# Setup phase: reordering the adapter transposes and the cross product across TensorE, ScalarE and VectorE, with PSUM bank reassignment and a new split of the W3 gathers

A Trainium2 kernel in raw Bass, reviewed for correctness before it was run.

## The reference

~~~python
import numpy as np
import jax
import jax.numpy as jnp
def _softmax(x, axis=-1):
    return jax.nn.softmax(x, axis=axis)
def _gelu(x):
    return jax.nn.gelu(x, approximate=True)
def _silu(x):
    return jax.nn.silu(x)
def _sigmoid(x):
    return jax.nn.sigmoid(x)
def _layernorm(x, axis=-1, eps=1e-05):
    m = jnp.mean(x, axis=axis, keepdims=True)
    v = jnp.var(x, axis=axis, keepdims=True)
    return (x - m) / jnp.sqrt(v + eps)
def _scatter_add(tgt, idx, src, axis=0):
    return tgt.at[idx].add(src)
def _segment_sum(src, seg, n):
    return jax.ops.segment_sum(src, seg, n)
kernel_name = 'mk_cond_resid_d4_seqx_r4_8ca259'
def setup_inputs(seed: int=0):
    np.random.seed(seed)
    _w = jnp.asarray
    def _rec_inputs():
        import jax
        import jax.numpy as jnp
        _rk = jax.random.key(seed)
        x = -0.000125 + 0.9999 * jax.random.normal(jax.random.fold_in(_rk, 1), (64, 64, 512), jnp.float32)
        _lenS = 64 - jax.random.randint(jax.random.fold_in(_rk, 7), (64,), 0, max(1, 64 // 4) + 1, jnp.int32)
        _lenS2 = 64 - jax.random.randint(jax.random.fold_in(_rk, 8), (64,), 0, max(1, 64 // 4) + 1, jnp.int32)
        itok_B_0_3 = jax.random.randint(jax.random.fold_in(_rk, 11), (64,), 0, 4, jnp.int32)
        itok_B_0_6 = jax.random.randint(jax.random.fold_in(_rk, 12), (64,), 0, 7, jnp.int32)
        itok_B_0_7 = jax.random.randint(jax.random.fold_in(_rk, 13), (64,), 0, 8, jnp.int32)
        itok_B_1_198 = jax.random.randint(jax.random.fold_in(_rk, 14), (64,), 1, 199, jnp.int32)
        return (x, itok_B_0_3, itok_B_0_6, itok_B_0_7, itok_B_1_198)
    x, itok_B_0_3, itok_B_0_6, itok_B_0_7, itok_B_1_198 = _rec_inputs()
    def _L0_cond_setup():
        import jax, jax.numpy as jnp
        import numpy as np
        B, S, D_IN, D_OUT, R, E = (8, 512, 512, 512, 16, 4)
        key = jax.random.key(seed)
        ks = jax.random.split(key, 7)
        x = jax.random.normal(ks[0], (B, S, D_IN), dtype=jnp.float32)
        W_base = jax.random.normal(ks[1], (D_OUT, D_IN), dtype=jnp.float32) * 0.02
        Wt = jax.random.normal(ks[2], (D_IN, D_IN), dtype=jnp.float32) * 0.02
        A = jax.random.normal(ks[3], (E, R, D_IN), dtype=jnp.float32) * 0.02
        B_w = jax.random.normal(ks[4], (E, D_OUT, R), dtype=jnp.float32) * 0.02
        Wp = jax.random.normal(ks[5], (D_OUT, D_OUT), dtype=jnp.float32) * 0.02
        scaling = jnp.ones((E,), dtype=jnp.float32)
        adapter_idx = jax.random.randint(ks[6], (B,), 0, E)
        return {'x': x, 'W_base': W_base, 'Wt': Wt, 'A': A, 'B_w': B_w, 'Wp': Wp, 'scaling': scaling, 'adapter_idx': adapter_idx}
    _L0_cond_all = _L0_cond_setup()
    _L0_cond_in = {k: v for k, v in _L0_cond_all.items() if k in ('W_base', 'Wt', 'A', 'B_w', 'Wp', 'scaling')}
    del _L0_cond_all
    def _L1_cond_setup():
        import jax, jax.numpy as jnp
        import numpy as np
        B, T, D_IN, D_OUT = (16, 512, 512, 512)
        N_ADAPTERS, RANK = (8, 16)
        key = jax.random.key(seed)
        k_x, k_w, k_a, k_b, k_s, k_idx = jax.random.split(key, 6)
        x = jax.random.normal(k_x, (B, T, D_IN), dtype=jnp.float32)
        W = jax.random.normal(k_w, (D_OUT, D_IN), dtype=jnp.float32) * (1.0 / np.sqrt(D_IN))
        A = jax.random.normal(k_a, (N_ADAPTERS, RANK, D_IN), dtype=jnp.float32) * 0.02
        Bm = jax.random.normal(k_b, (N_ADAPTERS, D_OUT, RANK), dtype=jnp.float32) * 0.02
        scalings = jnp.ones((N_ADAPTERS,), dtype=jnp.float32)
        adapter_idx = jax.random.randint(k_idx, (B,), 0, N_ADAPTERS, dtype=jnp.int32)
        return {'x': x, 'W': W, 'A': A, 'Bm': Bm, 'scalings': scalings, 'adapter_idx': adapter_idx}
    _L1_cond_all = _L1_cond_setup()
    _L1_cond_in = {k: v for k, v in _L1_cond_all.items() if k in ('W', 'A', 'Bm', 'scalings')}
    del _L1_cond_all
    def _L2_cond_setup():
        import jax, jax.numpy as jnp
        import numpy as np
        B, C, D, T, N_SUBJECTS = (128, 64, 64, 512, 8)
        key = jax.random.key(seed)
        kx, ks, kw = jax.random.split(key, 3)
        x = jax.random.normal(kx, (B, C, T), dtype=jnp.float32)
        subjects = jax.random.randint(ks, (B,), 0, N_SUBJECTS, dtype=jnp.int64)
        weights = jax.random.normal(kw, (N_SUBJECTS, C, D), dtype=jnp.float32) * (1.0 / C ** 0.5)
        return {'x': x, 'subjects': subjects, 'weights': weights}
    _L2_cond_all = _L2_cond_setup()
    _L2_cond_in = {k: v for k, v in _L2_cond_all.items() if k in ('weights',)}
    del _L2_cond_all
    def _L3_cond_setup():
        import jax, jax.numpy as jnp
        import numpy as np
        B, C, T = (128, 64, 512)
        S, D = (200, 64)
        key = jax.random.key(seed)
        k1, k2, k3 = jax.random.split(key, 3)
        x = jax.random.normal(k1, (B, C, T), dtype=jnp.float32)
        conditions = jax.random.randint(k2, (B,), 0, S, dtype=jnp.int64)
        weights = jax.random.normal(k3, (S, C, D), dtype=jnp.float32) / jnp.sqrt(jnp.float32(C))
        return {'x': x, 'conditions': conditions, 'weights': weights}
    _L3_cond_all = _L3_cond_setup()
    _L3_cond_in = {k: v for k, v in _L3_cond_all.items() if k in ('weights',)}
    del _L3_cond_all
    return {'x': x, 'itok_B_0_3': itok_B_0_3, 'itok_B_0_6': itok_B_0_6, 'itok_B_0_7': itok_B_0_7, 'itok_B_1_198': itok_B_1_198, 'L0_cond_W_base': _L0_cond_in['W_base'], 'L0_cond_Wt': _L0_cond_in['Wt'], 'L0_cond_A': _L0_cond_in['A'], 'L0_cond_B_w': _L0_cond_in['B_w'], 'L0_cond_Wp': _L0_cond_in['Wp'], 'L0_cond_scaling': _L0_cond_in['scaling'], 'L1_cond_W': _L1_cond_in['W'], 'L1_cond_A': _L1_cond_in['A'], 'L1_cond_Bm': _L1_cond_in['Bm'], 'L1_cond_scalings': _L1_cond_in['scalings'], 'L2_cond_weights': _L2_cond_in['weights'], 'L3_cond_weights': _L3_cond_in['weights']}
def reference(x, itok_B_0_3, itok_B_0_6, itok_B_0_7, itok_B_1_198, L0_cond_W_base, L0_cond_Wt, L0_cond_A, L0_cond_B_w, L0_cond_Wp, L0_cond_scaling, L1_cond_W, L1_cond_A, L1_cond_Bm, L1_cond_scalings, L2_cond_weights, L3_cond_weights):
    import jax
    import jax.numpy as jnp
    def _L0_cond_ref(x, W_base, Wt, A, B_w, Wp, scaling, adapter_idx):
        import jax, jax.numpy as jnp
        import numpy as np
        B, S, D_IN, D_OUT, R, E = (8, 512, 512, 512, 16, 4)
        base = jnp.einsum('bsi,oi->bso', x, W_base)
        h = jnp.einsum('bsi,ji->bsj', x, Wt)
        Ab = A[adapter_idx]
        Bb = B_w[adapter_idx]
        sc = scaling[adapter_idx]
        z = jnp.einsum('bsj,brj->bsr', h, Ab)
        l = jnp.einsum('bsr,bor->bso', z, Bb)
        lora_out = jnp.einsum('bso,po->bsp', l, Wp) * sc[:, None, None]
        return base + lora_out
    def _L1_cond_ref(x, W, A, Bm, scalings, adapter_idx):
        import jax, jax.numpy as jnp
        import numpy as np
        B, T, D_IN, D_OUT = (16, 512, 512, 512)
        N_ADAPTERS, RANK = (8, 16)
        H = jnp.einsum('btd,od->bto', x, W)
        A_b = A[adapter_idx]
        B_b = Bm[adapter_idx]
        s_b = scalings[adapter_idx]
        xa = jnp.einsum('btd,brd->btr', x, A_b)
        delta = jnp.einsum('btr,bor->bto', xa, B_b)
        delta = jax.lax.stop_gradient(delta * s_b[:, None, None])
        return H + delta
    def _L2_cond_ref(x, subjects, weights):
        import jax, jax.numpy as jnp
        import numpy as np
        B, C, D, T, N_SUBJECTS = (128, 64, 64, 512, 8)
        w = weights[subjects]
        out = jnp.einsum('bct,bcd->bdt', x, w)
        return out
    def _L3_cond_ref(x, conditions, weights):
        import jax, jax.numpy as jnp
        import numpy as np
        B, C, T = (128, 64, 512)
        S, D = (200, 64)
        w = weights[conditions]
        return jnp.einsum('bct,bcd->bdt', x, w)
    x = x + _L0_cond_ref(x, L0_cond_W_base, L0_cond_Wt, L0_cond_A, L0_cond_B_w, L0_cond_Wp, L0_cond_scaling, itok_B_0_3)
    x = x + _L1_cond_ref(x, L1_cond_W, L1_cond_A, L1_cond_Bm, L1_cond_scalings, itok_B_0_6)
    x = x + _L2_cond_ref(x, itok_B_0_7, L2_cond_weights)
    x = x + _L3_cond_ref(x, itok_B_1_198, L3_cond_weights)
    return x
_drawn_inputs = setup_inputs
def setup_inputs(seed=0):
    import zlib
    import numpy as np
    out = dict(_drawn_inputs(seed))
    spreads = {'L0_cond_scaling': (1.0, 0.6), 'L1_cond_scalings': (1.0, 0.6)}
    factors = {'L0_cond_Wt': 8.0,
     'L0_cond_A': 8.0,
     'L0_cond_B_w': 8.0,
     'L0_cond_Wp': 8.0,
     'L0_cond_W_base': 5.857}
    for name, (base, spread) in spreads.items():
        noise = np.random.default_rng([zlib.crc32(name.encode()), seed]).standard_normal(out[name].shape)
        drawn = base * np.exp(spread * noise) if base else spread * noise
        out[name] = jnp.asarray(drawn.astype(out[name].dtype))
    for name, factor in factors.items():
        out[name] = (out[name] * factor).astype(out[name].dtype)
    return out
~~~

## The kernel before

This version passed the check below.

Parts that the change does not touch are left out, as marked.

~~~python
from contextlib import ExitStack
import concourse.bass as bass
from concourse import mybir
ALU = mybir.AluOpType
ACT = mybir.ActivationFunctionType
F32 = mybir.dt.float32
F32R = mybir.dt.float32r
I32 = mybir.dt.int32
PART = 128
BATCH = 64
SEQ = 64
D = 512
RANK = 16
E0 = 4
E1 = 8
E2 = 8
E3 = 200
KC = D // PART
PAIRS = BATCH * SEQ // PART
QUAD = 4
QUADS = PAIRS // QUAD
EARLY_W3 = 26
R0 = E0 * RANK
R1 = E1 * RANK
T0_ROWS = E1 * R0
ZR = 4 * RANK
def p_slot(i):
    return QUAD * (i & 1)
def wait(eng, sem, value):
    if not isinstance(value, int) or value > 0:
        eng.wait_ge(sem, value)
def build(nc, x, e0_ids, e1_ids, e2_ids, e3_ids, w_base, w_t, a0, b0, w_p, s0, w1, a1, b1, s1, w2, w3, out):
    ctx = ExitStack()
    with ctx:
        def sb(name, shape, dt=F32, of=ctx):
            return of.enter_context(nc.sbuf_tensor(name, shape, dt))
        def sem(name):
            return ctx.enter_context(nc.semaphore(name))
        v_table = nc.dram_tensor("v_table", [T0_ROWS + R1, 2 * D], F32, kind="Internal").ap()
        ident = sb("ident", [PART, PART])
        ident2 = sb("ident2", [PART, SEQ])
        owner = sb("owner", [PART, E1])
        ids = sb("ids", [PART, 4, BATCH], I32)
        code_part = sb("code_part", [1, 3, BATCH], I32)
        ef_code = sb("ef_code", [1, PAIRS], I32)
        g_code = sb("g_code", [1, QUADS], I32)
        lane = sb("lane", [PART, PAIRS], I32)
        lane64 = sb("lane64", [PART, PAIRS], I32)
        w3_rows = sb("w3_rows", [PART, PAIRS], I32)
        first = ExitStack()
        w1_sb = sb("w1_sb", [PART, KC, D], of=first)
        wp_sb = sb("wp_sb", [PART, KC, D], of=first)
        first.close()
        g01 = sb("g01", [PART, 2, KC, D], F32R)
        second = ExitStack()
        wb_sb = sb("wb_sb", [PART, KC, D], of=second)
        wt_sb = sb("wt_sb", [PART, KC, D], of=second)
        second.close()
        xh = [sb(f"xh{n}", [PART, D], F32R) for n in range(2)]
        xl = [sb(f"xl{n}", [PART, D], F32R) for n in range(2)]
        y_rest = [sb(f"y_rest{n}", [PART, D]) for n in range(2)]
        u_sel = [sb(f"u_sel{n}", [PART, 2, KC, ZR], F32R) for n in range(2)]
        third = ExitStack()
        wpT = sb("wpT", [PART, 2, KC, D], F32R, of=third)
        third.close()
        t0_parts = sb("t0_parts", [PART, E1 // 2, 2, D], F32R, of=third)
# ... lines 67 to 72 left out
        g1 = sb("g1", [PART, 2, KC, D], F32R)
        a0_sb = sb("a0_sb", [R0, D])
        a1_sb = sb("a1_sb", [PART, D])
        b0_sb = sb("b0_sb", [PART, E0, KC, RANK])
        b1_sb = sb("b1_sb", [PART, E1, KC, RANK])
# ... lines 78 to 82 left out
        b1_by = sb("b1_by", [PART, KC, E1, RANK])
        a0T = sb("a0T", [PART, 2, KC, R0], F32R)
        a1T = sb("a1T", [PART, 2, KC, R1], F32R)
        v0 = sb("v0", [R0, D])
        v0T = sb("v0T", [PART, 2, KC, 2, R0], F32R)
        u0T = sb("u0T", [R0, D])
        gu1T = sb("gu1T", [PART, D])
        v1 = sb("v1", [PART, D])
        v1_parts = sb("v1_parts", [PART, 2, D], F32R)
        cross_all = sb("cross_all", [PART, E1, R0])
        cross = sb("cross", [PART, 2, E1, R0], F32R)
        v0g1 = sb("v0g1", [PART, D])
        t0_sum = sb("t0_sum", [PART, 2, D])
        u_tab = sb("u_tab", [PART, 2, KC, E0 + E1, RANK], F32R)
        w2T = sb("w2T", [PART, E2, SEQ])
        w3_all = sb("w3_all", [PART, PAIRS, SEQ])
        p_mix = sb("p_mix", [PART, 2 * QUAD, 2, PART], F32R)
        w2_diag = [sb(f"w2_diag{u}", [PART, PART]) for u in range(QUAD)]
        x_raw = sb("x_raw", [PART, QUAD, D])
        z = [sb(f"z{n}", [PART, PART], F32R) for n in range(2)]
        v_sel = [sb(f"v_sel{u}", [PART, 2, D], F32R) for u in range(QUAD)]
        y_ps = [ctx.enter_context(nc.psum_tensor(f"y_ps{n}", [PART, 2 * D], F32)) for n in range(2)]
        o_ps = [ctx.enter_context(nc.psum_tensor(f"o_ps{n}", [PART, D], F32)) for n in range(2)]
        z_ps = ctx.enter_context(nc.psum_tensor("z_ps", [PART, D], F32))
        p_ps = ctx.enter_context(nc.psum_tensor("p_ps", [PART, D], F32))
        bank = [y_ps[0][:, 0:D], y_ps[0][:, D:], y_ps[1][:, 0:D], y_ps[1][:, D:],
                o_ps[0][:, :], o_ps[1][:, :], z_ps[:, :], p_ps[:, :]]
        ones_set = sem("ones_set")
        ident_set = sem("ident_set")
        ident2_set = sem("ident2_set")
        zero_set = sem("zero_set")
        ids_in, e3_in = sem("ids_in"), sem("e3_in")
        a1_in, w1_in, wb_in = sem("a1_in"), sem("w1_in"), sem("wb_in")
        a0_in, wt_in = sem("a0_in"), sem("wt_in")
        wp_in = [sem(f"wp_in{h}") for h in range(2)]
        b0_in, b1_in, w2_in = sem("b0_in"), sem("b1_in"), sem("w2_in")
        w3_in = [sem(f"w3_in{n}") for n in range(3)]
        w1_plus, wb_plus = sem("w1_plus"), sem("wb_plus")
        b_scaled = sem("b_scaled")
        w3_plus = sem("w3_plus")
        setup_ps = sem("setup_ps")
        setup_act = sem("setup_act")
        setup_dve = sem("setup_dve")
        table_out = sem("table_out")
        iota_set, code_step, code_set, rows_set = sem("iota_set"), sem("code_step"), sem("code_set"), sem("rows_set")
        w2_placed = sem("w2_placed")
        p_done, ph_set, pl_set = sem("p_done"), sem("ph_set"), sem("pl_set")
        x_in = [sem(f"x_in{h}") for h in range(2)]
        xh_set, xl_set = sem("xh_set"), sem("xl_set")
        y_done, yh_set, yl_set = sem("y_done"), sem("yh_set"), sem("yl_set")
        rest_set = sem("rest_set")
        u_placed = sem("u_placed")
        z_done, zh_set, zl_set = sem("z_done"), sem("zh_set"), sem("zl_set")
        v_in = [sem(f"v_in{u}") for u in range(QUAD)]
        v_twice = sem("v_twice")
        o_done, o_set = sem("o_done"), sem("o_set")
        o_out = [sem(f"o_out{h}") for h in range(2)]
        x_rows = x.rearrange("(n b) s d -> n (b s) d", b=2).rearrange("n p d -> p n d")
        out_rows = out.rearrange("(n b) s d -> n (b s) d", b=2).rearrange("n p d -> p n d")
        w3_flat = w3.rearrange("e c d -> (e c) d")
        ORDER = {"wpT_0": 0, "wpT_1": 1, "wpT_2": 2, "wpT_3": 3, "v0": 4, "g1_0": 5, "g1_1": 6, "g1_2": 7,
                 "g1_3": 0, "a1T": 1, "v0T": 2, "w2T": 3, "a0T": 4, "cross": 5, "v1": 0, "v0g1": 6, "gu1T": 7,
                  "g01_0": 1, "t0_0": 2, "t0_1": 3, "t0_2": 4, "t0_3": 5, "gu1": 6, "u0T": 7,
                 "g01_1": 0, "u0": 1, "g01_2": 2, "g01_3": 3}
        ACT_STEPS = ["wpT_0", "b0_high", "wpT_1", "wpT_2", "wpT_3", "v0", "g1_0", "g1_1", "g1_2", "g1_3",
                     "a1T", "v0T", "a0T", "wb_high_0", "wb_high_1", "cross_high", "v1", "v1_high",
                     "wt_high", "v0g1", "gu1T", "g01_0", "t0_0_high", "t0_1_high", "t0_2_high", "t0_3_high",
                     "gu1", "u0T", "g01_1", "u0", "g01_2", "g01_3"]
        DVE_STEPS = ["wpT_0", "wpT_1", "wpT_2", "wpT_3", "b0_low", "g1_0", "g1_1", "g1_2", "g1_3", "v0T",
                     "a1T", "wb_low_0", "wb_low_1", "cross", "cross_low", "w2T_0", "w2T", "v1_low", "a0T",
                     "wt_low", "g01_0", "t0_0", "t0_1", "t0_0_low", "t0_2", "t0_1_low", "t0_3", "t0_2_low",
                     "t0_3_low", "gu1", "g01_1", "u0", "g01_2", "g01_3"]
        ACT_DONE = {name: n + 1 for n, name in enumerate(ACT_STEPS)}
        DVE_DONE = {name: n + 1 for n, name in enumerate(DVE_STEPS)}
        place = {name: n for n, name in enumerate(ORDER)}
        def bank_of(name):
            return bank[ORDER[name]]
        block = ctx.enter_context(nc.Block())
        @block.sync
        def _(sp):
            wp_rows = w_p.rearrange("(c p) d -> p c d", p=PART)
            sp.dma_start(wp_sb[:, 0:2, :], wp_rows[:, 0:2, :]).then_inc(wp_in[0], 16)
            sp.dma_start(ids[:, 3, :], e3_ids.partition_broadcast(PART)).then_inc(e3_in, 16)
            sp.dma_start(wp_sb[:, 2:4, :], wp_rows[:, 2:4, :]).then_inc(wp_in[1], 16)
            sp.dma_start(b0_sb[:, :, :, :], b0.rearrange("e (p s) r -> p e s r", s=KC)).then_inc(b0_in, 16)
            sp.dma_start(s0_sb[:, :], s0.partition_broadcast(PART)).then_inc(b0_in, 16)
            sp.dma_start(w1_sb[:, :, :], w1.rearrange("(c p) d -> p c d", p=PART)).then_inc(w1_in, 16)
            for n, t in enumerate((e0_ids, e1_ids, e2_ids)):
                sp.dma_start(ids[:, n, :], t.partition_broadcast(PART)).then_inc(ids_in, 16)
            sp.dma_start(a1_sb[:, :], a1.rearrange("f r d -> (f r) d")).then_inc(a1_in, 16)
            sp.dma_start(wb_sb[:, :, :], w_base.rearrange("(c p) d -> p c d", p=PART)).then_inc(wb_in, 16)
            sp.dma_start(b1_sb[:, :, :, :], b1.rearrange("e (p s) r -> p e s r", s=KC)).then_inc(b1_in, 16)
            sp.dma_start(s1_sb[:, :], s1.partition_broadcast(PART)).then_inc(b1_in, 16)
            sp.dma_start(a0_sb[:, :], a0.rearrange("e r d -> (e r) d")).then_inc(a0_in, 16)
            sp.dma_start(w2_sb[:, :, :], w2.rearrange("(n g) c d -> (g c) n d", g=2)).then_inc(w2_in, 16)
            sp.dma_start(wt_sb[:, :, :], w_t.rearrange("(c p) d -> p c d", p=PART)).then_inc(wt_in, 16)
            def load(i, h):
                wait(sp, xl_set, QUAD * (i - 1) + 2 * h + 2)
                sp.dma_start(x_raw[:, 2 * h:2 * h + 2, :],
                             x_rows[:, bass.ds(QUAD * i + 2 * h, 2), :]).then_inc(x_in[h], 16)
            def store_last(u):
                sp.wait_ge(o_set, QUAD * (QUADS - 1) + u + 1)
                sp.dma_start(out_rows[:, PAIRS - QUAD + u, :], o_sb[:, u, :]).then_inc(o_out[u // 2], 16)
            def store(i, h):
                sp.wait_ge(o_set, QUAD * i + 2 * h + 2)
                sp.dma_start(out_rows[:, bass.ds(QUAD * i + 2 * h, 2), :],
                             o_sb[:, 2 * h:2 * h + 2, :]).then_inc(o_out[h], 16)
            for h in range(2):
                load(0, h)
            def fetch_v(i, u):
                wait(sp, o_done, QUAD * (i - 1) + u + 1)
                code = sp.value_load(ef_code[0:1, bass.ds(QUAD * i + u, 1)], min_val=0, max_val=(E0 * E1) ** 2 - 1)
                for b in range(2):
                    ef = (code >> (5 * b)) & (E0 * E1 - 1)
                    f = (code >> (5 * b + 2)) & (E1 - 1)
                    for part, row in ((0, ef * RANK), (1, f * RANK + T0_ROWS)):
                        to = 32 * b + 16 * part
                        sp.dma_start(v_sel[u][to:to + RANK, :, :].rearrange("p h d -> p (h d)").bitcast(F32),
                                     v_table[bass.ds(row, RANK), :]).then_inc(v_in[u], 16)
            sp.wait_ge(setup_dve, DVE_DONE["v1_low"])
            sp.dma_start(v_table[T0_ROWS:, :],
                         v1_parts[:, :, :].rearrange("p h d -> p (h d)").bitcast(F32)).then_inc(table_out, 16)
            for n in range(E1 // 2):
                sp.wait_ge(setup_dve, DVE_DONE[f"t0_{n}_low"])
                sp.dma_start(v_table[PART * n:PART * n + PART, :],
                             t0_parts[:, n, :, :].rearrange("p h d -> p (h d)").bitcast(F32)).then_inc(table_out, 16)
# ... lines 209 to 227 left out
        def _(pool):
# ... lines 229 to 254 left out
                        col = 32 * b + 16 * part
                        nc.gpsimd.tensor_copy(
                            u_sel[u % 2][:, :, :, col:col + RANK],
                            u_tab[:, :, :, bass.ds(e, 1), :].rearrange("p h k a r -> p h k (a r)")
                        ).then_inc(u_placed, 1)
            pool.wait_ge(rows_set, 1)
            gather_w3(range(0, QUAD))
            pool.wait_ge(wb_in, 16)
            for k in range(KC):
                blk = wb_sb[:, k, PART * k:PART * k + PART]
                nc.gpsimd.tensor_tensor(blk, blk, ident[:, :], ALU.add).then_inc(wb_plus, 1)
            for t in v_sel:
                nc.gpsimd.memset(t[:, 1, :].bitcast(F32), 0.0).then_inc(zero_set, 1)
            gather_w3(range(QUAD, EARLY_W3))
            pool.wait_ge(code_set, 1)
            pool.wait_ge(setup_dve, DVE_DONE["u0"])
            for u in range(2):
                place_u(0, u)
            gather_w3(range(EARLY_W3, PAIRS))
            def turn(i, last=False):
                for u in range(QUAD):
                    if not (last and u >= 2):
                        pool.wait_ge(z_done, QUAD * i + u + 1)
                        place_u(i + (u + 2) // QUAD, (u + 2) % QUAD)
            turn(0)
            with pool.Fori(1, QUADS - 1) as i:
                turn(i)
            turn(QUADS - 1, last=True)
        @block.scalar
        def _(act):
            def read(name, dst, src):
                act.wait_ge(setup_ps, place[name] + 1)
                nc.scalar.activation(dst, src, ACT.Copy).then_inc(setup_act, 1)
            def read_table(name, first_e, heads, src):
                read(name, u_tab[:, 0, :, first_e:first_e + heads, :].rearrange("p k e r -> p k (e r)"),
                     src.rearrange("p (k r) -> p k r", k=KC))
            def high(dst, src):
                nc.scalar.activation(dst, src, ACT.Copy).then_inc(setup_act, 1)
            for s in range(KC):
                read(f"wpT_{s}", wpT[:, 0, s, :], bank_of(f"wpT_{s}"))
                if s == 0:
                    act.wait_ge(b_scaled, 1)
                    high(b0_by[:, 0, :, :, :], b0_now[:, :, :, :])
            read("v0", v0[:, :], bank_of("v0")[0:R0, :])
            for k in range(KC):
                read(f"g1_{k}", g1[:, 0, k, :], bank_of(f"g1_{k}"))
            read("a1T", a1T[:, 0, :, :].rearrange("p k r -> p (k r)"), bank_of("a1T"))
            read("v0T", v0T[:, 0, :, :, :], bank_of("v0T")[:, 0:KC * R0].rearrange("p (k r) -> p k r", k=KC)
                 .unsqueeze(2).to_broadcast([PART, KC, 2, R0]))
            read("a0T", a0T[:, 0, :, :].rearrange("p k r -> p (k r)"), bank_of("a0T")[:, 0:KC * R0])
            act.wait_ge(wb_plus, KC)
            for h in range(2):
                high(wb[:, 0, 2 * h:2 * h + 2, :], wb_sb[:, 2 * h:2 * h + 2, :])
            act.wait_ge(setup_dve, DVE_DONE["cross"])
            high(cross[:, 0, :, :], cross_all[:, :, :])
            read("v1", v1[:, :].rearrange("p (n s) -> p s n", s=KC),
                 bank_of("v1").rearrange("p (s n) -> p s n", s=KC))
            act.wait_ge(setup_act, ACT_DONE["v1"])
            high(v1_parts[:, 0, :], v1[:, :])
            act.wait_ge(wt_in, 16)
            high(wt[:, 0, :, :], wt_sb[:, :, :])
            read("v0g1", v0g1[:, :], bank_of("v0g1"))
            read("gu1T", gu1T[:, :], bank_of("gu1T"))
            read("g01_0", g01[:, 0, 0, :], bank_of("g01_0"))
            for n in range(E1 // 2):
                act.wait_ge(setup_dve, DVE_DONE[f"t0_{n}"])
                high(t0_parts[:, n, 0, :], t0_sum[:, n % 2, :])
            read_table("gu1", E0, E1, bank_of("gu1"))
            read("u0T", u0T[:, :], bank_of("u0T")[0:R0, :])
            read("g01_1", g01[:, 0, 1, :], bank_of("g01_1"))
            read_table("u0", 0, E0, bank_of("u0")[:, 0:KC * R0])
            read("g01_2", g01[:, 0, 2, :], bank_of("g01_2"))
            def split_x(i, u):
                i, u = i + u // QUAD, u % QUAD
                act.wait_ge(x_in[u // 2], 16 * (i + 1))
                wait(act, y_done, QUAD * i + u - 1)
                nc.scalar.activation(xh[u % 2][:, :], x_raw[:, u, :], ACT.Copy).then_inc(xh_set, 1)
            def high_y(i, u):
                i, u = i + u // QUAD, u % QUAD
                act.wait_ge(y_done, QUAD * i + u + 1)
                wait(act, o_done, QUAD * i + u - 1)
                nc.scalar.activation(yh[u % 2][:, :, :],
                                     y_ps[u % 2][:, :].rearrange("p (k h t) -> p h k t", k=KC, h=2)[:, 0],
                                     ACT.Copy).then_inc(yh_set, 1)
            def high_p(i):
                act.wait_ge(p_done, i + 1)
                wait(act, y_done, QUAD * (i - 1))
                for b in range(2):
                    rows = slice(SEQ * b, SEQ * b + SEQ)
                    nc.scalar.activation(p_mix[rows, bass.ds(p_slot(i), QUAD), 0, rows],
                                         p_ps[rows, 0:QUAD * SEQ].rearrange("p (n d) -> p n d", d=SEQ),
                                         ACT.Copy).then_inc(ph_set, 1)
            def double_v(i, u):
# ... lines 348 to 372 left out
            act.wait_ge(zero_set, 7 + QUAD)
            act.wait_ge(setup_dve, DVE_DONE["wt_low"])
            high_p(0)
            split_x(0, 0)
            split_x(0, 1)
            read("g01_3", g01[:, 0, 3, :], bank_of("g01_3"))
            act.wait_ge(table_out, 16 * (1 + E1 // 2))
            high_y(0, 0)
# ... lines 381 to 389 left out
        def _(dve):
            def link(ins):
                steps[0] += 1
                ins.then_inc(code_step, 1)
                dve.wait_ge(code_step, steps[0])
            steps = [0]
            dve.wait_ge(e3_in, 16)
            dve.wait_ge(iota_set, 1)
            for b in range(2):
                half = slice(SEQ * b, SEQ * b + SEQ)
                link(nc.vector.tensor_scalar(lane64[half, :], lane[half, :], float(-SEQ * b), None, ALU.add))
                last = nc.vector.scalar_tensor_tensor(
                    out=w3_rows[half, :], in0=ids[half, 3, :].rearrange("p (j b) -> p b j", b=2)[:, b],
                    scalar=float(SEQ), in1=lane64[half, :], op0=ALU.mult, op1=ALU.add)
                if b == 0:
                    link(last)
            last.then_inc(rows_set, 1)
            def scale(n, b_in, b_sb, b_by, s_sb):
                dve.wait_ge(b_in, 32)
                nc.vector.tensor_tensor(b_by[:, :, :, :].rearrange("p s e r -> p e s r"), b_sb[:, :, :, :],
                                        s_sb[:, :].unsqueeze(2).unsqueeze(3).to_broadcast([PART, n, KC, RANK]),
                                        ALU.mult).then_inc(b_scaled, 1)
            def read(name, dst, src, in1, op):
                dve.wait_ge(setup_ps, place[name] + 1)
                nc.vector.tensor_tensor(dst, src, in1, op).then_inc(setup_dve, 1)
            def low(dst, src, high, ready):
                dve.wait_ge(setup_act, ACT_DONE[ready])
                nc.vector.tensor_tensor(dst, src, high.bitcast(F32), ALU.subtract).then_inc(setup_dve, 1)
            def read_low(name, dst, src, high):
                dve.wait_ge(setup_act, ACT_DONE[name])
                read(name, dst, src, high.bitcast(F32), ALU.subtract)
            def read_low_table(name, first_e, heads, src):
                now = u_tab[:, :, :, first_e:first_e + heads, :].rearrange("p h k e r -> p h k (e r)")
                read_low(name, now[:, 1], src.rearrange("p (k r) -> p k r", k=KC), now[:, 0])
            scale(E0, b0_in, b0_sb, b0_now, s0_sb)
            for s in range(KC):
                read_low(f"wpT_{s}", wpT[:, 1, s, :], bank_of(f"wpT_{s}"), wpT[:, 0, s, :])
            low(b0_by[:, 1, :, :, :], b0_now[:, :, :, :], b0_by[:, 0, :, :, :], "b0_high")
            dve.wait_ge(ident_set, 2)
            dve.wait_ge(w1_in, 16)
            for k in range(KC):
                blk = w1_sb[:, k, PART * k:PART * k + PART]
                nc.vector.tensor_tensor(blk, blk, ident[:, :], ALU.add).then_inc(w1_plus, 1)
            for b in range(2):
                half = slice(SEQ * b, SEQ * b + SEQ)
                nc.vector.tensor_copy(ident2[half, :], ident[half, half]).then_inc(ident2_set, 1)
            for k in range(KC):
                read_low(f"g1_{k}", g1[:, 1, k, :], bank_of(f"g1_{k}"), g1[:, 0, k, :])
            read_low("v0T", v0T[:, 1, :, :, :], bank_of("v0T")[:, 0:KC * R0].rearrange("p (k r) -> p k r", k=KC)
                     .unsqueeze(2).to_broadcast([PART, KC, 2, R0]), v0T[:, 0, :, :, :])
            read_low("a1T", a1T[:, 1, :, :].rearrange("p k r -> p (k r)"), bank_of("a1T"),
                     a1T[:, 0, :, :].rearrange("p k r -> p (k r)"))
            scale(E1, b1_in, b1_sb, b1_by, s1_sb)
            for h in range(2):
                low(wb[:, 1, 2 * h:2 * h + 2, :], wb_sb[:, 2 * h:2 * h + 2, :], wb[:, 0, 2 * h:2 * h + 2, :],
                    f"wb_high_{h}")
            read("cross", cross_all[:, :, :], bank_of("cross")[:, 0:R0].unsqueeze(1).to_broadcast([PART, E1, R0]),
                 owner[:, :].unsqueeze(2).to_broadcast([PART, E1, R0]), ALU.mult)
            low(cross[:, 1, :, :], cross_all[:, :, :], cross[:, 0, :, :], "cross_high")
            w2_bank = bank_of("w2T")[0:SEQ, :].rearrange("p (g c) -> p g c", c=SEQ)
            eye = ident[0:SEQ, 0:SEQ].unsqueeze(1).to_broadcast([SEQ, E2, SEQ])
            for b in range(2):
                read("w2T", w2T[SEQ * b:SEQ * b + SEQ, :, :], w2_bank, eye, ALU.add)
            low(v1_parts[:, 1, :], v1[:, :], v1_parts[:, 0, :], "v1_high")
            read_low("a0T", a0T[:, 1, :, :].rearrange("p k r -> p (k r)"), bank_of("a0T")[:, 0:KC * R0],
                     a0T[:, 0, :, :].rearrange("p k r -> p (k r)"))
            dve.wait_ge(ids_in, 48)
            link(nc.vector.scalar_tensor_tensor(out=code_part[:, 0, :], in0=ids[0:1, 1, :], scalar=float(E0),
                                                in1=ids[0:1, 0, :], op0=ALU.mult, op1=ALU.add))
            ef = code_part[:, 0, :].rearrange("p (j b) -> p b j", b=2)
            link(nc.vector.scalar_tensor_tensor(out=ef_code[:, :], in0=ef[:, 1], scalar=float(E0 * E1),
                                                in1=ef[:, 0], op0=ALU.mult, op1=ALU.add))
            src, step_of = ids[0:1, 2, :], float(E2)
            for to in (code_part[:, 1, 0:BATCH // 2], code_part[:, 2, 0:BATCH // 4], g_code[:, :]):
                two = src.rearrange("p (j b) -> p b j", b=2)
                last = nc.vector.scalar_tensor_tensor(out=to, in0=two[:, 1], scalar=step_of, in1=two[:, 0],
                                                      op0=ALU.mult, op1=ALU.add)
                src, step_of = to, step_of * step_of
                if to.shape[1] > QUADS:
                    link(last)
            last.then_inc(code_set, 1)
            low(wt[:, 1, :, :], wt_sb[:, :, :], wt[:, 0, :, :], "wt_high")
            read_low("g01_0", g01[:, 1, 0, :], bank_of("g01_0"), g01[:, 0, 0, :])
            for n in range(E1 // 2):
                if n >= 2:
                    dve.wait_ge(setup_dve, DVE_DONE[f"t0_{n - 2}_low"])
                read(f"t0_{n}", t0_sum[:, n % 2, :], bank_of(f"t0_{n}"), v0g1[:, :], ALU.add)
                if n > 0:
                    low(t0_parts[:, n - 1, 1, :], t0_sum[:, (n - 1) % 2, :], t0_parts[:, n - 1, 0, :],
                        f"t0_{n - 1}_high")
            low(t0_parts[:, n, 1, :], t0_sum[:, n % 2, :], t0_parts[:, n, 0, :], f"t0_{n}_high")
            def split_x(i, u):
                i, u = i + u // QUAD, u % QUAD
                dve.wait_ge(xh_set, QUAD * i + u + 1)
                wait(dve, y_done, QUAD * i + u - 1)
                nc.vector.tensor_tensor(xl[u % 2][:, :], x_raw[:, u, :], xh[u % 2][:, :].bitcast(F32),
# ... lines 486 to 505 left out
            def add_w3(i):
# ... lines 507 to 510 left out
                w = w3_all[:, bass.ds(QUAD * i, QUAD), :]
                nc.vector.tensor_tensor(w, w, ident2[:, :].unsqueeze(1).to_broadcast([PART, QUAD, SEQ]),
                                        ALU.add).then_inc(w3_plus, 1)
            def load_g(i):
                return dve.value_load(g_code[0:1, bass.ds(i, 1)], min_val=0, max_val=E2 ** (2 * QUAD) - 1)
            def place_w2(i, code, pairs):
                wait(dve, p_done, i)
                for u in pairs:
                    for b in range(2):
                        g = (code >> (3 * (2 * u + b))) & (E2 - 1)
                        rows = slice(SEQ * b, SEQ * b + SEQ)
                        nc.vector.tensor_copy(w2_diag[u][rows, rows],
                                              w2T[rows, bass.ds(g, 1), :].rearrange("p a c -> p (a c)")
                                              ).then_inc(w2_placed, 1)
            def turn(i, last=False):
# ... lines 526 to 544 left out
            dve.wait_ge(zero_set, 7)
            dve.wait_ge(setup_dve, DVE_DONE["w2T"])
            dve.wait_ge(code_set, 1)
            place_w2(0, load_g(0), range(QUAD))
            read_low_table("gu1", E0, E1, bank_of("gu1"))
            read_low("g01_1", g01[:, 1, 1, :], bank_of("g01_1"), g01[:, 0, 1, :])
            read_low_table("u0", 0, E0, bank_of("u0")[:, 0:KC * R0])
            read_low("g01_2", g01[:, 1, 2, :], bank_of("g01_2"), g01[:, 0, 2, :])
            low_p(0)
            split_x(0, 0)
            split_x(0, 1)
            read_low("g01_3", g01[:, 1, 3, :], bank_of("g01_3"), g01[:, 0, 3, :])
            low_y(0, 0)
            turn(0)
# ... lines 559 to 561 left out
        @block.tensor
        def _(pe):
            def free_bank(name):
                last = None
                for before in list(ORDER)[:place[name]]:
                    if ORDER[before] == ORDER[name]:
                        last = before
                if last in ACT_DONE:
                    pe.wait_ge(setup_act, ACT_DONE[last])
                if last in DVE_DONE:
                    pe.wait_ge(setup_dve, DVE_DONE[last])
            def mm(dst, lhsT, rhs, start, stop):
                return nc.tensor.matmul(dst, lhsT, rhs, start=start, stop=stop)
            def product(dst, lhsT, rhs, chunks=KC):
                for k in range(chunks):
                    for a, b in ((0, 0), (0, 1), (1, 0)):
                        last = mm(dst, lhsT(a, k), rhs(b, k), k == 0 and a == b == 0, k == chunks - 1 and a == 1)
                return last
            def flip(name, src, chunks, rows=PART):
                for k in range(chunks):
                    last = nc.tensor.transpose(bank_of(name)[:, rows * k:rows * k + rows],
                                               src[:, PART * k:PART * k + PART], ident[0:rows, 0:rows])
                last.then_inc(setup_ps, 1)
            def g01_rows(t):
                free_bank(f"g01_{t}")
                product(bank_of(f"g01_{t}"), lambda a, k: wb[:, a, k, PART * t:PART * t + PART],
                        lambda b, k: g1[:, b, k, :]).then_inc(setup_ps, 1)
            def keep_warm(count):
                for _ in range(count):
                    nc.tensor.transpose(p_ps[:, 0:PART], ident[:, :], ident[:, :])
            pe.wait_ge(ident_set, 1)
            keep_warm(12)
            for h in range(2):
                pe.wait_ge(wp_in[h], 16)
                for s in range(KC):
                    for o in range(2 * h, 2 * h + 2):
                        last = nc.tensor.transpose(bank_of(f"wpT_{s}")[:, PART * o:PART * o + PART],
                                                   wp_sb[:, o, s::KC], ident[:, :])
                    if h == 1:
                        last.then_inc(setup_ps, 1)
            keep_warm(24)
            pe.wait_ge(setup_dve, DVE_DONE["b0_low"])
            product(bank_of("v0")[0:R0, :], lambda a, s: b0_by[:, a, s, :, :].rearrange("p e r -> p (e r)"),
                    lambda b, s: wpT[:, b, s, :]).then_inc(setup_ps, 1)
            pe.wait_ge(w1_plus, KC)
            for k in range(KC):
                free_bank(f"g1_{k}")
                for o in range(KC):
                    last = nc.tensor.transpose(bank_of(f"g1_{k}")[:, PART * o:PART * o + PART],
                                               w1_sb[:, o, PART * k:PART * k + PART], ident[:, :])
                last.then_inc(setup_ps, 1)
            pe.wait_ge(a1_in, 16)
            free_bank("a1T")
            flip("a1T", a1_sb, KC)
            free_bank("v0T")
            pe.wait_ge(setup_act, ACT_DONE["v0"])
            flip("v0T", v0, KC, R0)
            pe.wait_ge(w2_in, 16)
            free_bank("w2T")
            for n in range(E2 // 2):
                last = nc.tensor.transpose(bank_of("w2T")[0:SEQ, PART * n:PART * n + PART],
                                           w2_sb[:, n, :], ident[:, :])
            last.then_inc(setup_ps, 1)
            pe.wait_ge(a0_in, 16)
            free_bank("a0T")
            flip("a0T", a0_sb, KC, R0)
            free_bank("cross")
            pe.wait_ge(setup_dve, DVE_DONE["a1T"])
            product(bank_of("cross")[:, 0:R0], lambda a, k: a1T[:, a, k, :],
                    lambda b, k: v0T[:, b, k, 0, :]).then_inc(setup_ps, 1)
            free_bank("v1")
            pe.wait_ge(b_scaled, 2)
            for s in range(KC):
                last = nc.tensor.transpose(bank_of("v1")[:, PART * s:PART * s + PART],
                                           b1_by[:, s, :, :].rearrange("p e r -> p (e r)"), ident[:, :])
            last.then_inc(setup_ps, 1)
            free_bank("v0g1")
            product(bank_of("v0g1"), lambda a, k: v0T[:, a, k, :, :].rearrange("p t r -> p (t r)"),
                    lambda b, k: g1[:, b, k, :]).then_inc(setup_ps, 1)
            free_bank("gu1T")
            pe.wait_ge(setup_dve, DVE_DONE["wb_low_1"])
            product(bank_of("gu1T"), lambda a, k: a1T[:, a, k, :], lambda b, k: wb[:, b, k, :]).then_inc(setup_ps, 1)
            g01_rows(0)
            pe.wait_ge(setup_dve, DVE_DONE["v1_low"])
            for n in range(E1 // 2):
                free_bank(f"t0_{n}")
                product(bank_of(f"t0_{n}"), lambda a, k: cross[:, a, 2 * n:2 * n + 2, :].rearrange("p f r -> p (f r)"),
                        lambda b, k: v1_parts[:, b, :], chunks=1).then_inc(setup_ps, 1)
            free_bank("gu1")
            pe.wait_ge(setup_act, ACT_DONE["gu1T"])
            flip("gu1", gu1T, KC)
            free_bank("u0T")
            pe.wait_ge(setup_dve, DVE_DONE["wt_low"])
            product(bank_of("u0T")[0:R0, :], lambda a, k: a0T[:, a, k, :],
                    lambda b, k: wt[:, b, k, :]).then_inc(setup_ps, 1)
            g01_rows(1)
            free_bank("u0")
            pe.wait_ge(setup_act, ACT_DONE["u0T"])
            flip("u0", u0T, KC, R0)
            g01_rows(2)
            def token_mix(i):
                pe.wait_ge(w2_placed, 2 * QUAD * (i + 1))
                pe.wait_ge(w3_plus, i + 1)
                wait(pe, pl_set, 2 * i)
                for u in range(QUAD):
                    last = mm(p_ps[:, SEQ * u:SEQ * u + SEQ], w2_diag[u][:, :],
                              w3_all[:, bass.ds(QUAD * i + u, 1), :].rearrange("p a d -> p (a d)"), True, True)
                last.then_inc(p_done, 1)
            def mix(i, u):
                i, u = i + u // QUAD, u % QUAD
                pe.wait_ge(xl_set, QUAD * i + u + 1)
                wait(pe, yl_set, QUAD * i + u - 1)
                if u == 0:
                    pe.wait_ge(pl_set, 2 * (i + 1))
                both = p_mix[:, bass.ds(p_slot(i) + u, 1), :, :].rearrange("p a h d -> p (a h d)")
                for k in range(KC):
                    at = 2 * PART * k
                    cols = slice(PART * k, PART * k + PART)
                    mm(y_ps[u % 2][:, at:at + 2 * PART], xh[u % 2][:, cols], both, True, False)
                    last = mm(y_ps[u % 2][:, at:at + PART], xl[u % 2][:, cols],
                              p_mix[:, bass.ds(p_slot(i) + u, 1), 0, :].rearrange("p a d -> p (a d)"), False, True)
                last.then_inc(y_done, 1)
            def step(i, u, last):
# ... lines 685 to 706 left out
                mm(o_ps[n][:, :], z[n][:, :], v_sel[u][:, 1, :], False, True).then_inc(o_done, 1)
            pe.wait_ge(setup_act, ACT_DONE["u0T"])
            token_mix(0)
            g01_rows(3)
            pe.wait_ge(setup_dve, DVE_DONE["u0"])
            mix(0, 0)
            pe.wait_ge(setup_dve, DVE_DONE["g01_3"])
            for u in range(QUAD):
                step(0, u, False)
# ... lines 716 to 720 left out
_INS = ['x', 'itok_B_0_3', 'itok_B_0_6', 'itok_B_0_7', 'itok_B_1_198',
        'L0_cond_W_base', 'L0_cond_Wt', 'L0_cond_A', 'L0_cond_B_w', 'L0_cond_Wp', 'L0_cond_scaling',
        'L1_cond_W', 'L1_cond_A', 'L1_cond_Bm', 'L1_cond_scalings', 'L2_cond_weights', 'L3_cond_weights']
def kernel(**inputs):
# ... lines 725 to 730 left out
    for name in _INS:
        a = _np.ascontiguousarray(inputs[name])
        arrays[f"in_{name}_dram"] = a
        args.append(nc.dram_tensor(f"in_{name}_dram", a.shape, _mybir.dt.from_np(a.dtype), kind="ExternalInput").ap())
    args.append(nc.dram_tensor("out_dram", (BATCH, SEQ, D), F32, kind="ExternalOutput").ap())
# ... lines 736 to 739 left out
~~~

## The change

The setup chain that ends in the adapter tables is shortened by moving its front earlier. The A1 transpose now fills the gap before W1 is ready, the v0 transpose follows the first W1 block, and the cross product starts as soon as both are split into high and low parts, ahead of the W2 and A0 transposes. Bank numbers in `ORDER` and the step lists for ScalarE and VectorE are rewritten to match, and `v0g1` gets its own wait for the last W1 block. One W3 gather moves from before the first `place_u` to after it.

~~~diff
--- before.py
+++ after.py
@@ -18,9 +18,9 @@
 KC = D // PART
 PAIRS = BATCH * SEQ // PART
 QUAD = 4
 QUADS = PAIRS // QUAD
-EARLY_W3 = 26
+EARLY_W3 = 25
 R0 = E0 * RANK
 R1 = E1 * RANK
 T0_ROWS = E1 * R0
 ZR = 4 * RANK
@@ -139,18 +139,18 @@
         o_out = [sem(f"o_out{h}") for h in range(2)]
         x_rows = x.rearrange("(n b) s d -> n (b s) d", b=2).rearrange("n p d -> p n d")
         out_rows = out.rearrange("(n b) s d -> n (b s) d", b=2).rearrange("n p d -> p n d")
         w3_flat = w3.rearrange("e c d -> (e c) d")
-        ORDER = {"wpT_0": 0, "wpT_1": 1, "wpT_2": 2, "wpT_3": 3, "v0": 4, "g1_0": 5, "g1_1": 6, "g1_2": 7,
-                 "g1_3": 0, "a1T": 1, "v0T": 2, "w2T": 3, "a0T": 4, "cross": 5, "v1": 0, "v0g1": 6, "gu1T": 7,
-                  "g01_0": 1, "t0_0": 2, "t0_1": 3, "t0_2": 4, "t0_3": 5, "gu1": 6, "u0T": 7,
+        ORDER = {"wpT_0": 0, "wpT_1": 1, "wpT_2": 2, "wpT_3": 3, "v0": 4, "a1T": 1, "g1_0": 5, "v0T": 2,
+                 "g1_1": 6, "g1_2": 7, "g1_3": 0, "cross": 3, "w2T": 2, "a0T": 4, "v1": 0, "v0g1": 6, "gu1T": 7,
+                 "g01_0": 1, "t0_0": 2, "t0_1": 3, "t0_2": 4, "t0_3": 5, "gu1": 6, "u0T": 7,
                  "g01_1": 0, "u0": 1, "g01_2": 2, "g01_3": 3}
-        ACT_STEPS = ["wpT_0", "b0_high", "wpT_1", "wpT_2", "wpT_3", "v0", "g1_0", "g1_1", "g1_2", "g1_3",
-                     "a1T", "v0T", "a0T", "wb_high_0", "wb_high_1", "cross_high", "v1", "v1_high",
+        ACT_STEPS = ["wpT_0", "b0_high", "wpT_1", "wpT_2", "wpT_3", "v0", "a1T", "g1_0", "v0T", "g1_1",
+                     "g1_2", "g1_3", "a0T", "wb_high_0", "wb_high_1", "cross_high", "v1", "v1_high",
                      "wt_high", "v0g1", "gu1T", "g01_0", "t0_0_high", "t0_1_high", "t0_2_high", "t0_3_high",
                      "gu1", "u0T", "g01_1", "u0", "g01_2", "g01_3"]
-        DVE_STEPS = ["wpT_0", "wpT_1", "wpT_2", "wpT_3", "b0_low", "g1_0", "g1_1", "g1_2", "g1_3", "v0T",
-                     "a1T", "wb_low_0", "wb_low_1", "cross", "cross_low", "w2T_0", "w2T", "v1_low", "a0T",
+        DVE_STEPS = ["wpT_0", "wpT_1", "wpT_2", "wpT_3", "b0_low", "a1T", "v0T", "g1_0", "g1_1",
+                     "g1_2", "g1_3", "wb_low_0", "wb_low_1", "cross", "cross_low", "w2T_0", "w2T", "v1_low", "a0T",
                      "wt_low", "g01_0", "t0_0", "t0_1", "t0_0_low", "t0_2", "t0_1_low", "t0_3", "t0_2_low",
                      "t0_3_low", "gu1", "g01_1", "u0", "g01_2", "g01_3"]
         ACT_DONE = {name: n + 1 for n, name in enumerate(ACT_STEPS)}
         DVE_DONE = {name: n + 1 for n, name in enumerate(DVE_STEPS)}
@@ -295,13 +295,14 @@
                 if s == 0:
                     act.wait_ge(b_scaled, 1)
                     high(b0_by[:, 0, :, :, :], b0_now[:, :, :, :])
             read("v0", v0[:, :], bank_of("v0")[0:R0, :])
+            read("a1T", a1T[:, 0, :, :].rearrange("p k r -> p (k r)"), bank_of("a1T"))
             for k in range(KC):
                 read(f"g1_{k}", g1[:, 0, k, :], bank_of(f"g1_{k}"))
-            read("a1T", a1T[:, 0, :, :].rearrange("p k r -> p (k r)"), bank_of("a1T"))
-            read("v0T", v0T[:, 0, :, :, :], bank_of("v0T")[:, 0:KC * R0].rearrange("p (k r) -> p k r", k=KC)
-                 .unsqueeze(2).to_broadcast([PART, KC, 2, R0]))
+                if k == 0:
+                    read("v0T", v0T[:, 0, :, :, :], bank_of("v0T")[:, 0:KC * R0].rearrange("p (k r) -> p k r", k=KC)
+                         .unsqueeze(2).to_broadcast([PART, KC, 2, R0]))
             read("a0T", a0T[:, 0, :, :].rearrange("p k r -> p (k r)"), bank_of("a0T")[:, 0:KC * R0])
             act.wait_ge(wb_plus, KC)
             for h in range(2):
                 high(wb[:, 0, 2 * h:2 * h + 2, :], wb_sb[:, 2 * h:2 * h + 2, :])
@@ -432,14 +433,14 @@
                 nc.vector.tensor_tensor(blk, blk, ident[:, :], ALU.add).then_inc(w1_plus, 1)
             for b in range(2):
                 half = slice(SEQ * b, SEQ * b + SEQ)
                 nc.vector.tensor_copy(ident2[half, :], ident[half, half]).then_inc(ident2_set, 1)
+            read_low("a1T", a1T[:, 1, :, :].rearrange("p k r -> p (k r)"), bank_of("a1T"),
+                     a1T[:, 0, :, :].rearrange("p k r -> p (k r)"))
+            read_low("v0T", v0T[:, 1, :, :, :], bank_of("v0T")[:, 0:KC * R0].rearrange("p (k r) -> p k r", k=KC)
+                     .unsqueeze(2).to_broadcast([PART, KC, 2, R0]), v0T[:, 0, :, :, :])
             for k in range(KC):
                 read_low(f"g1_{k}", g1[:, 1, k, :], bank_of(f"g1_{k}"), g1[:, 0, k, :])
-            read_low("v0T", v0T[:, 1, :, :, :], bank_of("v0T")[:, 0:KC * R0].rearrange("p (k r) -> p k r", k=KC)
-                     .unsqueeze(2).to_broadcast([PART, KC, 2, R0]), v0T[:, 0, :, :, :])
-            read_low("a1T", a1T[:, 1, :, :].rearrange("p k r -> p (k r)"), bank_of("a1T"),
-                     a1T[:, 0, :, :].rearrange("p k r -> p (k r)"))
             scale(E1, b1_in, b1_sb, b1_by, s1_sb)
             for h in range(2):
                 low(wb[:, 1, 2 * h:2 * h + 2, :], wb_sb[:, 2 * h:2 * h + 2, :], wb[:, 0, 2 * h:2 * h + 2, :],
                     f"wb_high_{h}")
@@ -602,21 +603,26 @@
             keep_warm(24)
             pe.wait_ge(setup_dve, DVE_DONE["b0_low"])
             product(bank_of("v0")[0:R0, :], lambda a, s: b0_by[:, a, s, :, :].rearrange("p e r -> p (e r)"),
                     lambda b, s: wpT[:, b, s, :]).then_inc(setup_ps, 1)
+            pe.wait_ge(a1_in, 16)
+            free_bank("a1T")
+            flip("a1T", a1_sb, KC)
             pe.wait_ge(w1_plus, KC)
             for k in range(KC):
                 free_bank(f"g1_{k}")
                 for o in range(KC):
                     last = nc.tensor.transpose(bank_of(f"g1_{k}")[:, PART * o:PART * o + PART],
                                                w1_sb[:, o, PART * k:PART * k + PART], ident[:, :])
                 last.then_inc(setup_ps, 1)
-            pe.wait_ge(a1_in, 16)
-            free_bank("a1T")
-            flip("a1T", a1_sb, KC)
-            free_bank("v0T")
-            pe.wait_ge(setup_act, ACT_DONE["v0"])
-            flip("v0T", v0, KC, R0)
+                if k == 0:
+                    free_bank("v0T")
+                    pe.wait_ge(setup_act, ACT_DONE["v0"])
+                    flip("v0T", v0, KC, R0)
+            free_bank("cross")
+            pe.wait_ge(setup_dve, DVE_DONE["v0T"])
+            product(bank_of("cross")[:, 0:R0], lambda a, k: a1T[:, a, k, :],
+                    lambda b, k: v0T[:, b, k, 0, :]).then_inc(setup_ps, 1)
             pe.wait_ge(w2_in, 16)
             free_bank("w2T")
             for n in range(E2 // 2):
                 last = nc.tensor.transpose(bank_of("w2T")[0:SEQ, PART * n:PART * n + PART],
@@ -624,19 +630,16 @@
             last.then_inc(setup_ps, 1)
             pe.wait_ge(a0_in, 16)
             free_bank("a0T")
             flip("a0T", a0_sb, KC, R0)
-            free_bank("cross")
-            pe.wait_ge(setup_dve, DVE_DONE["a1T"])
-            product(bank_of("cross")[:, 0:R0], lambda a, k: a1T[:, a, k, :],
-                    lambda b, k: v0T[:, b, k, 0, :]).then_inc(setup_ps, 1)
             free_bank("v1")
             pe.wait_ge(b_scaled, 2)
             for s in range(KC):
                 last = nc.tensor.transpose(bank_of("v1")[:, PART * s:PART * s + PART],
                                            b1_by[:, s, :, :].rearrange("p e r -> p (e r)"), ident[:, :])
             last.then_inc(setup_ps, 1)
             free_bank("v0g1")
+            pe.wait_ge(setup_dve, DVE_DONE["g1_3"])
             product(bank_of("v0g1"), lambda a, k: v0T[:, a, k, :, :].rearrange("p t r -> p (t r)"),
                     lambda b, k: g1[:, b, k, :]).then_inc(setup_ps, 1)
             free_bank("gu1T")
             pe.wait_ge(setup_dve, DVE_DONE["wb_low_1"])
~~~

## The check

The check is the build for the chip, then a run in the instruction-level simulator with its race detector on. The run must end, and the outputs must be finite and agree with the reference within bounds. The ways it can end:

A. it passes
B. a data race: two accesses to the same memory (SBUF, PSUM or DRAM) that nothing orders, a PSUM bank conflict among them
C. a semaphore race: a wait that different increments can meet, or an increment or clear that is not ordered with a wait and can change what the wait sees
D. deadlock or hang: instructions wait on each other for ever, whether the build finds the cycle, the simulator stops, or the run times out
E. NaN or inf turns up in an output or on the way
F. wrong values: finite, but they differ from the reference by more than the check allows
G. a read of memory that was never written or still holds another tile's data, or an access out of bounds
H. the build refuses the kernel: no space, an operand or instruction that the hardware rules do not allow, or a check of the builder such as low-precision accumulation
I. the chip stops the program with an error

## The review, before the run

The greatest risk is a mismatch between the three hand-kept lists and the code, because every wait on `setup_ps`, `setup_act` or `setup_dve` is a position in one of them.

**TensorE order against `ORDER`.** The code issues wpT_0..3, v0, a1T, g1_0, v0T, g1_1, g1_2, g1_3, cross, w2T, a0T, v1, v0g1, gu1T and then the unchanged tail. Each adds one to `setup_ps`. `place` gives a1T=5, g1_0=6, v0T=7, g1_1=8, g1_3=10, cross=11, w2T=12, a0T=13, v1=14. This agrees, so each `place[name] + 1` wait means the right product.

**ScalarE.** The code runs v0 (6), a1T (7), g1_0 (8), v0T (9, inside `if k == 0`), g1_1..3 (10–12), a0T (13), wb_high (14, 15), cross_high (16). `ACT_STEPS` agrees.

**VectorE.** The code runs b0_low (5), a1T (6), v0T (7), g1_0..3 (8–11), wb_low (12, 13), cross (14), cross_low (15), w2T twice (16, 17), v1_low (18), a0T (19). `DVE_STEPS` agrees. The `w1_plus`, `ident2_set` and `b_scaled` increments use other semaphores and do not shift the count.

**Bank reuse.** `free_bank` finds the latest earlier holder:
- a1T in 1 follows wpT_1, v0T in 2 follows wpT_2, g1_3 in 0 follows wpT_0. Each waits for both readers.
- cross moves to 3 and follows wpT_3, which both engines read and both lists hold.
- w2T moves to 2 and follows v0T, so it waits for ACT 9 and DVE 7.
- t0_0 in 2 follows w2T (DVE 17, the second read). t0_1 in 3 follows cross (DVE 14, its only PSUM reader).
- t0_3 in 5 now follows g1_0 (ACT 8, DVE 8).
- a0T/v0, v1/g1_3, v0g1/g1_1, gu1T/g1_2 and g01_0/a1T all resolve to the true last holder.

The Trainium skill's PSUM page says that even two reading engines collide in one bank and quadrant. `read_low` waits for `ACT_DONE[name]` first, so ScalarE and VectorE never read one bank together.

**Operands.** cross waits for `DVE_DONE["v0T"]` = 7. That covers the a1T low part (6), and the high parts follow through the ACT waits inside `read_low`. v0g1 used to be covered by the old a1T wait, which came after all g1 lows; the explicit `DVE_DONE["g1_3"]` = 11 replaces it. gu1T and g01_0 sit behind wb_low_1 (13), which also covers a1T and g1. The v0 transpose still waits for `ACT_DONE["v0"]`.

**Deadlock.** The a1T transpose needs only `a1_in` and the wpT_1 reads. SP issues that DMA with no earlier wait. VectorE performs the four `w1_plus` adds before it waits for a1T, so g1_0 can proceed. PE's v0T needs ACT 6 and the wpT_2 reads. VectorE's v0T then needs ACT 9, which needs g1_0 and v0T from PE, and neither depends on a later VectorE step. PE's cross waits for VectorE 7, and w2T and a0T follow. ScalarE's a0T then releases wb_high, which wb_low needs. No cycle.

**Aliased SBUF.** g01 lies over w1_sb and wp_sb; its first write follows PE's g01_0, after every w1 transpose. t0_parts lies over wpT, whose last reader is v0. Neither order changes.

**Shapes and numerics.** Operands, layouts and accumulation flags are the same; only the order and the banks differ. Each read region is fully written: 512 columns for a1T, 256 for v0T, 64 for cross.

**Least trusted place: `EARLY_W3 = 25`.** The bodies of `gather_w3` and `add_w3` are partly hidden. The two ranges still cover 4..31 exactly once. Both 25 and 26 fall inside quad 6 (pairs 24–27), so a wait chosen by quad is unchanged, and counts derived from the constant move with it. Only a hard-coded count or a two-pair stride would break, and the per-pair ranges make that unlikely.

Chances: A 93%, B 2%, C 1%, D 2%, E 0.3%, F 0.7%, G 0.5%, H 0.3%, I 0.2%.

Forecast: A.

## The result

The version passed the check.

## Which parts matter

Each of these was run through the same check:

- the change without its part at lines 606 to 606 (from `pe.wait_ge(w1_plus, KC)`) of the kernel before: deadlocked ("DeadlockException: Deadlock detected! / simulate(): machine quiescent with 6 timeline(s) still parked — deadlock: /   core 0 I-1075: parked on SemWait { wait: SyncWait { sync_type: semaphore, id: 144, ant_name: Some("z_done"), wait_mode: sem_ge_imm, wait_value: Some(1), wait_reg: None }, receive_overhead_ns: 8 }")
- the change without its part at lines 613 to 618 (from `pe.wait_ge(a1_in, 16)`) of the kernel before: failed with a data race ("PsumBankConflict: PSUM bank conflict (core 0): Activation READ(y_ps0) and the earlier PE WRITE(y_ps0) both use PSUM bank 1, partitions 0-31, and nothing orders them: the earlier instruction is PE instruction #88 and engine Activation is only synchronized with PE instructions through #68. Two engines may not access one 2048-byte PSUM bank within the same 32-partition quadrant at the same time, reads included and whether or not their bytes overlap (here partitions 0-127 on PE and 0-127 on Activation): the bank is one single-ported RAM per partition and the")

## Why

Each printed wait on `setup_ps`, `setup_act` or `setup_dve` is a position in a hand-kept list, so the change holds because six edits agree: the TensorE, ScalarE and VectorE code order, `ORDER`, `ACT_STEPS` and `DVE_STEPS`. The two left-out runs show what happens when TensorE's order departs from the lists.

**One increment per entry.** `ORDER` has 28 names, and `read` waits for `place[name] + 1`. Without the inserted block before `pe.wait_ge(w1_plus, KC)`, the a1T transpose is gone from both its old and its new place, so TensorE gives 27 increments.

Walked by hand, the earlier waits are still met, one product late, until the end of setup. In code order, TensorE then does `g01_rows(3)` and `mix(0, 0)` and reaches `pe.wait_ge(setup_dve, DVE_DONE["g01_3"])`, which is 34, ahead of its first `step`. ScalarE's `read("g01_3", ...)` comes after two `split_x` calls and needs `setup_ps` at 28. VectorE's `read_low("g01_3", ...)` needs ScalarE's step first.

So ScalarE waits for an increment that never comes, VectorE waits for ScalarE, and TensorE waits for VectorE. The deadlock message prints a wait on `z_done` for 1; in the printed code that wait stands in Pool's `turn(0)`. The message names no engine, and most of the body of `step`, where `z_done` is presumably incremented, is left out.

**The a1T bank.** a1T sits in bank 1, which is `y_ps[0][:, D:]`. Its guard is `free_bank("a1T")`, which finds wpT_1 as the earlier holder and waits for both readers. That guard protects one write only.

Without the part at lines 613 to 618, the old a1T and v0T block stays after the g1 loop, beside the new a1T block. TensorE then transposes a1T twice. The same part holds the new `cross` product, whose old place is deleted elsewhere, so `cross` is missing and the total stays 28. Counting TensorE transposes and matmuls from 1: 12 warm-up, 16 for wpT, 24 warm-up, 12 for v0 and 4 for the first a1T make 68; 16 for g1 and 4 for the second a1T make 88.

Those are the two numbers in the message. ScalarE's read was met by the first a1T, through #68, while #88 wrote bank 1 again. The second `free_bank("a1T")` looks only at names before a1T, so it never waits for a1T's own readers.

**Other reuse.** cross in bank 3 waits for both wpT_3 reads. w2T in bank 2 waits for v0T's readers, ScalarE 9 and VectorE 7. t0_1 follows cross, whose only PSUM reader is VectorE step 14, and t0_3 follows g1_0. VectorE's `read_low` waits for `ACT_DONE[name]` first, so where both engines read a product, the two reads are ordered.

**Operands.** cross waits for `DVE_DONE["v0T"]`, 7, which includes a1T at 6. The old order, a1T last at 11, also covered all g1 lows for v0g1. The new line `pe.wait_ge(setup_dve, DVE_DONE["g1_3"])` states that need. By the code it is not the only cover: `free_bank("v1")`, earlier on TensorE, finds g1_3 in bank 0 and already waits for 11.

Waiting for a1T at its new number, 6, before cross would not have covered v0T's low part (not run).

**Not settled.** No run isolates `EARLY_W3 = 25`; the bodies of `gather_w3` and `add_w3` are left out. The list edits and the `g1_3` wait were not run alone either. No run shown measures whether setup got faster.

## On a chip

The pass says nothing about time on a chip, and the reordering is about time; no measurement is shown. For PSUM in setup, the signal from TensorE to its readers is of the kind hardware needs, because `setup_ps` is incremented by the last matmul or transpose itself, which the Trainium skill's page "PSUM — Partial Sum Buffer" requires for a completion signal. The low-level behaviour of the float32r products on silicon is not shown here.

## The review in hindsight

The forecast was right. The deciding step was setting the TensorE issue order beside `ORDER`, then the ScalarE and VectorE code beside their step lists, with numbers. Both left-out runs fail where TensorE's order departs from those lists: an increment missing in one, a bank written twice for one name in the other.

The bank-reuse list was the second support. It named the true last holder for each moved product, including w2T after v0T and t0_1 after cross.

One small gap: the review says of the old a1T wait that "the explicit `DVE_DONE["g1_3"]` = 11 replaces it". That names the new line alone. `free_bank("v1")` comes earlier on the same engine, resolves to g1_3 in bank 0 and already waits for 11, so the new line states the dependence but is not needed for it. The review itself listed v1/g1_3 among the holders without drawing that conclusion.

Naming `EARLY_W3` as the least trusted place was fair given the hidden bodies, though no run bears on it.

## What to carry to other kernels

When waits are positions in hand-kept lists, a move must change the issue order and every list that records it together. Count the increments against the list length: one product dropped left 27 against 28, and by the walk above the hang surfaced at the end of setup. An equal count does not show that the order agrees: the run with a1T issued twice and `cross` missing still had 28. Check also that each product is issued once, because a bank guard that looks only for earlier holders does not protect a bank from a second write under the same name; that gave a PSUM bank conflict. Two engines on one bank and quadrant must be ordered even when both only read.
